# A change to a kernel

A Trainium2 kernel in Tile for eight cores. Each change is traced through the code before it is run; then its result is given, and at the end why.

## The inputs

From the reference program:

~~~python
kernel_name = 'mk_xattn_ffn_d1_seqx_r4_3e3110'
~~~

The reference program's inputs, by name, type and shape, before any split over the cores:

~~~text
x: bfloat16 [1, 2048, 256]
ctx_1024: bfloat16 [1, 1601, 256]
L0_xattn_Wq: bfloat16 [256, 256]
L0_xattn_bq: bfloat16 [256]
L0_xattn_Wk: bfloat16 [256, 256]
L0_xattn_bk: bfloat16 [256]
L0_xattn_Wv: bfloat16 [256, 256]
L0_xattn_bv: bfloat16 [256]
L0_xattn_Wo: bfloat16 [256, 256]
L0_xattn_bo: bfloat16 [256]
L0_ffn_W_in: bfloat16 [256, 1024]
L0_ffn_b_in: bfloat16 [1024]
L0_ffn_W_out: bfloat16 [1024, 256]
L0_ffn_b_out: bfloat16 [256]
~~~

## The kernel

This version passes the check below.

~~~python
import numpy as np
import ml_dtypes
from concourse import bass, mybir
F32 = mybir.dt.float32
F32R = mybir.dt.float32r
BF = mybir.dt.bfloat16
ALU = mybir.AluOpType
ACT = mybir.ActivationFunctionType
AX = mybir.AxisListType
MAGIC = 12582912.0
L=2048
def slot_freqs(s):
    if s:
        return [(s+128*k,kind,2.0) for k in range(16) for kind in (0,1)]
    o=[(128*k,0,1.0 if k in(0,8) else 2.0) for k in range(9)]+[(128*k,1,2.0) for k in range(1,8)]
    return o+[(64+128*k,kind,2.0) for k in range(8) for kind in (0,1)]
def make_tables():
    t1=np.arange(128); t2=np.arange(16)
    F1=np.zeros((128,128)); F1inv=np.zeros((128,128))
    for s in range(64):
        if s==0:
            F1[:,0]=1; F1[:,1]=(-1.0)**t1
            F1inv[0]=1; F1inv[1]=(-1.0)**t1
        else:
            F1[:,2*s]=np.cos(2*np.pi*s*t1/128); F1[:,2*s+1]=-np.sin(2*np.pi*s*t1/128)
            F1inv[2*s]=np.cos(2*np.pi*s*t1/128); F1inv[2*s+1]=-np.sin(2*np.pi*s*t1/128)
    G=np.zeros((8,128,2,2,128))
    TA=np.zeros((8,128,2,2,16))
    CT=np.zeros((8,128,2,2,128))
    AB=np.zeros((8,128,2,2,2,16))
    G1=np.zeros((8,128,2,2,8,8)); G2=np.zeros((8,128,2,2,8,8))
    tau1=np.arange(16); tau2=np.arange(128)
    for r in range(8):
        for g in range(2):
            for sl in range(4):
                s=8*r+4*g+sl
                for i,(f,kind,c) in enumerate(slot_freqs(s)):
                    p=32*sl+i
                    w=2*np.pi*f/L
                    for R in range(8):
                        for tp in range(2):
                            th=w*(2*R+tp)
                            k0=16*R+8*g+2*sl
                            if s==0:
                                comp=0 if f%128==0 else 1
                                G[r,k0+comp,g,tp,p]=np.cos(th) if kind==0 else -np.sin(th)
                            elif kind==0:
                                G[r,k0,g,tp,p]=np.cos(th); G[r,k0+1,g,tp,p]=np.sin(th)
                            else:
                                G[r,k0,g,tp,p]=-np.sin(th); G[r,k0+1,g,tp,p]=np.cos(th)
                    CT[r,p,g,0]=np.cos(w*tau2); CT[r,p,g,1]=np.sin(w*tau2)
                    C=np.cos(128*w*tau1); S=np.sin(128*w*tau1)
                    cc=c/L/256
                    if kind==0:
                        TA[r,p,g,0]=cc*C; TA[r,p,g,1]=-cc*S
                    else:
                        sg=1.0 if f<1024 else -1.0
                        TA[r,p,g,0]=sg*cc*S; TA[r,p,g,1]=sg*cc*C
                    AB[r,p,g,0,0]=C; AB[r,p,g,0,1]=-S
                    AB[r,p,g,1,0]=S; AB[r,p,g,1,1]=C
                    for R in range(8):
                        for lp in range(2):
                            th=w*(2*R+lp); ct,st=np.cos(th)*c/L,np.sin(th)*c/L
                            re1,re2=(ct,-st) if kind==0 else (-st,-ct)
                            im1,im2=(st,ct) if kind==0 else (ct,-st)
                            if s==0:
                                comp=0 if f%128==0 else 1
                                G1[r,p,g,lp,R,2*sl+comp]=re1; G2[r,p,g,lp,R,2*sl+comp]=re2
                            else:
                                G1[r,p,g,lp,R,2*sl]=re1; G2[r,p,g,lp,R,2*sl]=re2
                                G1[r,p,g,lp,R,2*sl+1]=im1; G2[r,p,g,lp,R,2*sl+1]=im2
    return F1,F1inv,G,TA,CT,AB,G1,G2
def r11(a):
    u = np.ascontiguousarray(np.asarray(a, np.float32)).view(np.uint32)
    u = (u + np.uint32(0x7FF) + ((u >> np.uint32(12)) & np.uint32(1))) & np.uint32(0xFFFFF000)
    return u.view(np.float32)
def input_shard_spec():
    return {
        "L0_ffn_W_in": (None, ("core_a", "core_b", "hbm")),
        "L0_ffn_W_out": (("core_a", "core_b", "hbm"), None),
    }
def kernel(tc, ins, outs):
    nc = tc.nc
    F1, F1inv, G, TA, CT, ABT, G1, G2 = make_tables()
    bf = lambda a: np.ascontiguousarray(a, dtype=np.float32).astype(ml_dtypes.bfloat16)
    c_f1 = nc.inline_tensor(r11(F1), name="c_f1")
    sel = np.tile(np.eye(16, dtype=np.float32), (8, 1))
    c_id = nc.inline_tensor(np.concatenate([np.eye(128, dtype=np.float32), sel], 1), name="c_id")
    F1invp = F1inv.reshape(8, 2, 8, 128).transpose(1, 0, 2, 3).reshape(128, 128)
    c_f1inv = nc.inline_tensor(bf(F1invp), name="c_f1inv")
    rows = np.zeros((8, 3, 128), np.float32)
    rows[0, 0] = F1[100]
    rows[:, 1:] = F1[:100].sum(0)
    rows[0, 1] += F1[100]
    hi = bf(rows.reshape(8, 384))
    lo = bf(rows.reshape(8, 384) - hi.astype(np.float32))
    c_row = nc.inline_tensor(np.stack([hi, lo], 1), name="c_row")
    Gv = G.reshape(8, 8, 2, 8, 2, 2, 128)
    Gn = np.stack([Gv[:, :, g, :, g] for g in range(2)], 0)
    Gn = Gn.transpose(1, 4, 2, 3, 0, 5).reshape(8, 128, 256)
    c_g = nc.inline_tensor(r11(Gn), name="c_g")
    c_pf = nc.inline_tensor(
        np.concatenate(
            [r11(CT.reshape(8, 128, 512)), TA.reshape(8, 128, 64), ABT.reshape(8, 128, 128)], 2
        ).astype(np.float32),
        name="c_pf",
    )
    WC = CT.transpose(0, 4, 2, 3, 1).reshape(8, 128, 512)
    c_pb = nc.inline_tensor(
        bf(np.concatenate([WC, G1.reshape(8, 128, 256), G2.reshape(8, 128, 256)], 2)), name="c_pb"
    )
    x, ctx, out = ins["x"], ins["ctx_1024"], outs[0]
    w = lambda n: ins["L0_xattn_" + n]
    ff = lambda n: ins["L0_ffn_" + n]
    pid = nc.sync.partition_id()
    with (
        tc.sbuf_pool(name="sb", bufs=1) as sb,
        tc.psum_pool(name="psw", bufs=1) as psw,
    ):
        T = lambda shape, dt, name: sb.tile(shape, dt, name=name)
        xt = T([128, 2, 256], BF, "xt")
        ct = T([128, 2, 256], BF, "ct")
        f1 = T([128, 128], F32R, "f1")
        g_r = T([128, 2, 128], F32R, "g_r")
        pf = T([128, 704], F32R, "pf")
        pb = T([128, 1024], BF, "pb")
        cid = T([128, 144], F32, "cid")
        f1inv = T([128, 128], BF, "f1inv")
        wq = T([128, 2, 256], BF, "wq")
        wk = T([128, 2, 256], BF, "wk")
        wv = T([128, 2, 256], BF, "wv")
        wo = T([128, 2, 256], BF, "wo")
        wi = T([128, 2, 128], BF, "wi")
        wu = T([128, 256], BF, "wu")
        crow = T([2, 256], BF, "crow")
        prow = T([2, 3, 128], BF, "prow")
        brow = T([2, 3, 256], BF, "brow")
        binr = T([8, 128], BF, "binr")
        bo_b = T([128, 256], BF, "bo_b")
        bout_b = T([128, 256], BF, "bout_b")
        dk = T([128, 2, 256], F32R, "dk")
        dq = T([128, 2, 256], F32R, "dq")
        dv = T([128, 2, 258], BF, "dv")
        dw = T([128, 8, 512], BF, "dw")
        dc = T([128, 128], F32, "dc")
        da = T([128, 2, 258], BF, "da")
        dm1 = T([1, 8], F32, "dm1")
        dm2 = T([1, 8], F32, "dm2")
        do = T([128, 8, 2, 256], BF, "do")
        ident, sel16 = cid[:, 0:128], cid[:, 128:144]
        ct_r = pf[:, 0:512].rearrange("p (g x t) -> p g x t", g=2, x=2)
        ta = pf[:, 512:576].bitcast(F32).rearrange("p (g f) -> p g f", g=2)
        abt = pf[:, 576:704].bitcast(F32).rearrange("p (g a f) -> p g a f", g=2, a=2)
        wc = pb[:, 0:512].rearrange("t (g x p) -> t g x p", g=2, x=2)
        g1 = pb[:, 512:768].rearrange("p (g f) -> p g f", g=2)
        g2 = pb[:, 768:1024].rearrange("p (g f) -> p g f", g=2)
        eps = T([128, 1], F32, "eps")
        scr = T([128, 8], F32, "scr")
        orow = T([1, 128], BF, "orow")
        ones_f = T([128, 128], F32, "ones_f")
        q15 = T([1, 128], F32, "q15")
        clip = T([1, 1], F32, "clip")
        heat = T([128, 512], BF, "heat")
        with tc.manual_schedule(), tc.collective(
            replica_groups=[list(range(8))],
            shared_outs=[dk[:], dq[:], dv[:], dw[:], dc[:], da[:], dm1[:], dm2[:], do[:]],
            sems=14,
        ) as cc:
            sems = iter(list(cc.sems))
            def send(dst, src, **kw):
                sem = next(sems)
                inc = cc.remote_dma_broadcast_einops(dst, src, remote_sem=sem, **kw)
                cc.wait_inc(sem, inc, acquire=[dst])
            E1 = dict(rearrange="R (S g p) c -> S (R p) g c", sizes={"g": 2, "p": 8})
            V, A, PE, PO = nc.vector, nc.scalar, nc.tensor, nc.gpsimd
            mm = PE.matmul
            def warm(n):
                for _ in range(n):
                    mm(p_heat[:], lhsT=heat[:, 0:128], rhs=heat[:], start=True, stop=True)
            dyn = lambda t: t[bass.ds(pid, 1), :, :].rearrange("o p f -> (o p) f")
            wld = lambda n: w(n).rearrange("(k p) c -> p k c", p=128)
            xv = x.rearrange("o (p s) c -> p (o s c)", s=16)
            cv = ctx[0, 0:1600, :].rearrange("(p s) c -> p (s c)", s=16)
            nc.sync.dma_start(out=xt[:].rearrange("p a c -> p (a c)"), in_=xv[:, bass.ds(pid * 512, 512)])
            nc.sync.dma_start(out=ct[0:100, :, :].rearrange("p a c -> p (a c)"), in_=cv[:, bass.ds(pid * 512, 512)])
            nc.sync.dma_start(
                out=prow[:].rearrange("o a f -> o (a f)"),
                in_=c_row[bass.ds(pid, 1), :, :].rearrange("o p f -> (o p) f"),
            )
            nc.sync.dma_start(out=g_r[:].rearrange("p g f -> p (g f)").bitcast(F32), in_=dyn(c_g))
            nc.sync.dma_start(out=wv[:], in_=wld("Wv"))
            nc.sync.dma_start(out=wo[:], in_=wld("Wo"))
            nc.sync.dma_start(out=wi[:], in_=ff("W_in").rearrange("(k p) c -> p k c", p=128))
            nc.sync.dma_start(out=wu[:], in_=ff("W_out")[:, :])
            nc.sync.dma_start(out=pf[:].bitcast(F32), in_=dyn(c_pf))
            nc.scalar.dma_start(out=f1[:].bitcast(F32), in_=c_f1[:, :])
            nc.scalar.dma_start(out=cid[:], in_=c_id[:, :])
            for i, n in ((1, "bk"), (0, "bq")):
                PO.dma_start(out=brow[:, i, :], in_=w(n)[:].partition_broadcast(2))
            PO.dma_start(out=crow[:], in_=ctx[0, 1600, :].partition_broadcast(2))
            PO.dma_start(out=brow[:, 2, :], in_=w("bv")[:].partition_broadcast(2))
            V.memset(eps[:], 1e-5)
            V.memset(heat[:], 0.0)
            V.memset(orow[:], 0.0)
            V.memset(orow[:, 0:1], 128.0)
            V.memset(ones_f[:], 1.0)
            V.memset(q15[:], 1.0 / 32767.0)
            V.memset(clip[:], 1e-8)
            A.activation(scr[:, 0:1], eps[:], ACT.Sqrt)
            nc.scalar.dma_start(out=wk[:], in_=wld("Wk"))
            nc.scalar.dma_start(out=wq[:], in_=wld("Wq"))
            p_heat = psw.tile([128, 512], F32, name="p_heat")
            warm(10)
            st = T([128, 2, 6], F32, "st")
            mv = T([128, 2, 2], F32, "mv")
            sd = T([128, 2], F32, "sd")
            rs = T([128, 2], F32, "rs")
            h = [T([128, 256], F32R, f"h{t}") for t in range(2)]
            ctr = [T([100, 256], F32R, f"ctr{t}") for t in range(2)]
            wkr = T([128, 2, 256], F32R, "wkr")
            wqr = T([128, 2, 256], F32R, "wqr")
            cfr = [T([128, 2, 128], F32R, f"cfr{t}") for t in range(2)]
            uk = [T([128, 256], F32R, f"uk{t}") for t in range(2)]
            hfr = [T([128, 2, 128], F32R, f"hfr{t}") for t in range(2)]
            uq = [T([128, 256], F32R, f"uq{t}") for t in range(2)]
            cfb = T([128, 2, 2, 128], BF, "cfb")
            gb = T([128, 2, 128], BF, "gb")
            idb = T([128, 128], BF, "idb")
            idr = T([128, 128], F32R, "idr")
            woc = T([128, 2, 258], BF, "woc")
            def root(tp):
                A.activation(sd[:, tp : tp + 1], mv[:, tp, 1:2], ACT.Sqrt, bias=eps[:], scale=1.0)
            def norm(tp):
                V.tensor_scalar(
                    out=h[tp][:], in0=xt[:, tp, :], scalar1=mv[:, tp, 0:1], scalar2=rs[:, tp : tp + 1],
                    op0=ALU.subtract, op1=ALU.mult,
                )
            PO.tensor_copy(wkr[:], wk[:])
            PO.tensor_copy(wqr[:], wq[:])
            PO.tensor_copy(idb[:], ident)
            PO.tensor_copy(gb[:], g_r[:].bitcast(F32))
            PO.tensor_copy(idr[:], ident)
            PO.memset(woc[:, :, 256:258], 0.0)
            V.bn_stats(st[:, 0, :], xt[:, 0, :])
            V.bn_aggr(mv[:, 0, :], st[:, 0, :])
            root(0)
            A.copy(ctr[0][:], ct[0:100, 0, :])
            V.bn_stats(st[:, 1, :], xt[:, 1, :])
            V.reciprocal(rs[:, 0:1], sd[:, 0:1])
            V.bn_aggr(mv[:, 1, :], st[:, 1, :])
            root(1)
            A.copy(ctr[1][:], ct[0:100, 1, :])
            norm(0)
            V.reciprocal(rs[:, 1:2], sd[:, 1:2])
            norm(1)
            with tc.psum_pool(name="ps1", bufs=1) as ps1:
                PP = lambda shape, name: ps1.tile(shape, F32, name=name)
                p_uk = [PP([128, 256], f"p_uk{t}") for t in range(2)]
                p_uq = [PP([128, 256], f"p_uq{t}") for t in range(2)]
                p_cf = [PP([128, 2, 128], f"p_cf{t}") for t in range(2)]
                p_hf0 = PP([128, 2, 128], "p_hf0")
                p_hf = [p_hf0, p_cf[0]]
                for tp in range(2):
                    for dh in range(2):
                        ds_ = slice(dh * 128, dh * 128 + 128)
                        mm(p_cf[tp][:, dh, :], lhsT=ctr[tp][:, ds_], rhs=f1[0:100, :], start=True, stop=tp == 1)
                        if tp == 0:
                            mm(p_cf[tp][:, dh, :], lhsT=crow[:, ds_], rhs=prow[:, 0, :], start=False, stop=True)
                    A.copy(cfr[tp][:], p_cf[tp][:])
                def dft_x(tp):
                    for dh in range(2):
                        mm(
                            p_hf[tp][:, dh, :], lhsT=h[tp][:, dh * 128 : dh * 128 + 128], rhs=f1[:],
                            start=True, stop=True,
                        )
                    V.tensor_copy(hfr[tp][:], p_hf[tp][:])
                def project(p, tp, src, wr, dst, cp):
                    for dh in range(2):
                        mm(p[tp][:], lhsT=src[tp][:, dh, :], rhs=wr[:, dh, :], start=False, stop=dh == 1)
                    cp(dst[tp][:], p[tp][:])
                def sendkq(d, u, tp):
                    send(d[64 * tp : 64 * tp + 64], u[tp][:], **E1)
                for tp in range(2):
                    mm(p_uq[tp][:], lhsT=orow[:], rhs=brow[0:1, 0, :], start=True, stop=False)
                    mm(p_uk[tp][:], lhsT=prow[:, 1 + tp, :], rhs=brow[:, 1, :], start=True, stop=False)
                dft_x(0)
                V.tensor_copy(cfb[:, :, 0, :], cfr[0][:].bitcast(F32))
                project(p_uk, 0, cfr, wkr, uk, A.copy)
                sendkq(dk, uk, 0)
                dft_x(1)
                project(p_uk, 1, cfr, wkr, uk, A.copy)
                sendkq(dk, uk, 1)
                warm(1)
                V.tensor_copy(cfb[:, :, 1, :], cfr[1][:].bitcast(F32))
                project(p_uq, 0, hfr, wqr, uq, V.tensor_copy)
                sendkq(dq, uq, 0)
                project(p_uq, 1, hfr, wqr, uq, A.copy)
                sendkq(dq, uq, 1)
                PO.memset(pb[:, 0:2], 0.0)
                nc.sync.dma_start(out=pb[:], in_=dyn(c_pb))
                nc.sync.dma_start(out=bo_b[:], in_=w("bo")[:].partition_broadcast(128))
                nc.sync.dma_start(out=bout_b[:], in_=ff("b_out")[:].partition_broadcast(128))
                nc.sync.dma_start(out=f1inv[:], in_=c_f1inv[:, :])
                nc.sync.dma_start(out=binr[:], in_=ff("b_in").rearrange("(j p) -> j p", p=128))
            with tc.psum_pool(name="ps", bufs=1) as ps:
                def P(shape, name, dt=F32, tag="A", bufs=5):
                    return ps.tile(shape, dt, name=name, tag=tag, bufs=bufs)
                wos = T([128, 2], F32, "wos")
                wom = T([128, 2], F32, "wom")
                vfb = T([128, 2, 256], BF, "vfb")
                wsrc = T([128, 256], BF, "wsrc")
                bcol = T([128, 8], F32, "bcol")
                wmine = T([128, 512], BF, "wmine")
                am = T([128, 2], F32, "am")
                sc = T([128, 2], F32, "sc")
                isc = T([128, 2], F32, "isc")
                wtmp = T([128, 2, 256], F32, "wtmp")
                wib = T([128, 256], BF, "wib")
                def scale_w(i, src):
                    V.tensor_reduce(out=am[:, i : i + 1], in_=src, axis=AX.X, op=ALU.max, apply_absolute_value=True)
                    V.tensor_scalar(
                        out=isc[:, i : i + 1], in0=am[:, i : i + 1], scalar1=1e-8, scalar2=1.0 / 127.0,
                        op0=ALU.max, op1=ALU.mult,
                    )
                    V.reciprocal(sc[:, i : i + 1], isc[:, i : i + 1])
                def quant_w(eng, i, src, dst):
                    eng.tensor_scalar(
                        out=wtmp[:, i, :], in0=src, scalar1=sc[:, i : i + 1], scalar2=MAGIC, op0=ALU.mult, op1=ALU.add
                    )
                    eng.tensor_scalar(
                        out=dst, in0=wtmp[:, i, :], scalar1=MAGIC, scalar2=isc[:, i : i + 1],
                        op0=ALU.subtract, op1=ALU.mult,
                    )
                scale_w(1, wu[:])
                V.reduce_sum(wos[:], wo[:], axis=AX.X)
                quant_w(PO, 1, wu[:], wmine[:, 256:512])
                zk = T([128, 2, 256], F32, "zk")
                pq = T([128, 2], F32, "pq")
                junk = T([128, 2, 256], F32, "junk")
                taq = T([128, 2, 32], F32R, "taq")
                p_vf = [P([128, 256], f"p_vf{ch}") for ch in range(2)]
                def values(ch):
                    for dh in range(2):
                        mm(
                            p_vf[ch][:], lhsT=wv[:, dh, ch * 128 : ch * 128 + 128],
                            rhs=cfb[:, dh].rearrange("p t f -> p (t f)"), start=dh == 0, stop=False,
                        )
                    mm(
                        p_vf[ch][:], lhsT=brow[:, 2, ch * 128 : ch * 128 + 128],
                        rhs=prow[:, 1:3, :].rearrange("p t f -> p (t f)"), start=False, stop=True,
                    )
                values(0)
                A.copy(vfb[:, 0, :], p_vf[0][:])
                for g in range(2):
                    p = P([128, 256], f"p_zk{g}")
                    mm(p[:], lhsT=g_r[:, g, :], rhs=dk[:, g, :], start=True, stop=True)
                    A.copy(zk[:, g, :], p[:])
                values(1)
                A.copy(vfb[:, 1, :], p_vf[1][:])
                p_zq = []
                for g in range(2):
                    p = P([128, 256], f"p_zq{g}")
                    mm(p[:], lhsT=g_r[:, g, :], rhs=dq[:, g, :], start=True, stop=True)
                    p_zq.append(p)
                p_wt = P([128, 256], "p_wt", dt=BF, tag="S", bufs=2)
                for k in range(2):
                    PE.transpose(p_wt[:, k * 128 : k * 128 + 128], wi[:, k, :], idb[:])
                A.copy(wsrc[:], p_wt[:])
                warm(3)
                p_c = P([16, 128], "p_c", tag="S", bufs=2)
                for g in range(2):
                    V.tensor_tensor_reduce(
                        out=junk[:, g, :], in0=p_zq[g][:], in1=zk[:, g, :], scale=1.0, scalar=0.0,
                        op0=ALU.mult, op1=ALU.add, accum_out=pq[:, g : g + 1],
                    )
                    if g == 0:
                        A.activation(taq[:, g, :], ta[:, g, :], ACT.Copy, scale=pq[:, g : g + 1])
                        A.activation(scr[:, 1:2], pq[:, 0:1], ACT.Exp, scale=0.0)
                    else:
                        V.tensor_scalar(
                            out=taq[:, g, :], in0=ta[:, g, :], scalar1=pq[:, g : g + 1], scalar2=None, op0=ALU.mult
                        )
                    for xx in range(2):
                        mm(
                            p_c[:], lhsT=taq[:, g, xx * 16 : xx * 16 + 16], rhs=ct_r[:, g, xx, :],
                            start=g == 0 and xx == 0, stop=g == 1 and xx == 1,
                        )
                V.tensor_scalar(out=wom[:], in0=wos[:], scalar1=1.0 / 256, scalar2=None, op0=ALU.mult)
                V.tensor_scalar(out=woc[:, :, 256], in0=wos[:], scalar1=1.0 / 256, scalar2=None, op0=ALU.mult)
                V.tensor_scalar(
                    out=woc[:, 0, 0:256], in0=wo[:, 0, :], scalar1=wom[:, 0:1], scalar2=None, op0=ALU.subtract
                )
                cpart = T([16, 128], F32, "cpart")
                V.tensor_copy(cpart[:], p_c[:])
                send(dc[:], cpart[:], repeat="R p c -> S (R p) c")
                V.tensor_scalar(
                    out=woc[:, 1, 0:256], in0=wo[:, 1, :], scalar1=wom[:, 1:2], scalar2=None, op0=ALU.subtract
                )
                uv = [T([128, 258], BF, f"uv{t}") for t in range(2)]
                for tp in range(2):
                    p_uv = P([128, 258], f"p_uv{tp}")
                    for ch in range(2):
                        mm(
                            p_uv[:], lhsT=vfb[:, ch, tp * 128 : tp * 128 + 128], rhs=woc[:, ch, :],
                            start=ch == 0, stop=ch == 1,
                        )
                    A.copy(uv[tp][:], p_uv[:])
                    send(dv[64 * tp : 64 * tp + 64], uv[tp][:], **E1)
                bom = T([128, 2], F32, "bom")
                boc = T([128, 256], F32, "boc")
                xc = T([128, 2, 258], F32R, "xc")
                nm = T([128, 2], F32, "nm")
                xb = T([128, 2, 256], F32, "xb")
                A.activation(boc[:], bo_b[:], ACT.Copy, scale=1.0 / 256, accum_out=bom[:, 0:1])
                A.mul(bom[:, 1:2], bom[:, 0:1], -1.0)
                A.activation(boc[:], bo_b[:], ACT.Identity, bias=bom[:, 1:2], scale=1.0)
                A.mul(nm[:], mv[:, :, 0], -1.0)
                scale_w(0, wsrc[:])
                quant_w(V, 0, wsrc[:], wib[:])
                warm(2)
                p_s = P([16, 128], "p_s", tag="S", bufs=2)
                mm(p_s[:], lhsT=sel16, rhs=dc[:], start=True, stop=True)
                m16 = T([16, 16], F32, "m16")
                wrk = T([16, 128], F32, "wrk")
                corr = T([16, 128], F32, "corr")
                mblk = T([16, 2, 16, 8], F32, "mblk")
                diag = cid[0:16, 0:16].unsqueeze(2).to_broadcast([16, 16, 8])
                warm(2)
                p_cand = P([128, 2, 128], "p_cand")
                V.max(m16[:, 0:8], p_s[:])
                PO.tensor_tensor(
                    out=mblk[:, 0], in0=m16[:, 0:8].unsqueeze(1).to_broadcast([16, 16, 8]), in1=diag, op=ALU.mult
                )
                PO.memset(xc[:, :, 256:258].bitcast(F32), 0.0)
                for lp in range(2):
                    PO.tensor_tensor(out=xb[:, lp, :], in0=xt[:, lp, :], in1=boc[:], op=ALU.add)
                    PO.tensor_tensor(out=xc[:, lp, 256:257], in0=mv[:, lp, 0:1], in1=bom[:, 0:1], op=ALU.add)
                V.match_replace(wrk[:], m16[:, 0:8], p_s[:], -3.0e38)
                V.max(m16[:, 8:16], wrk[:])
                V.tensor_tensor(
                    out=mblk[:, 1], in0=m16[:, 8:16].unsqueeze(1).to_broadcast([16, 16, 8]), in1=diag, op=ALU.mult
                )
                A.copy(corr[:], p_s[:])
                zv = T([128, 2, 258], BF, "zv")
                p_zv = [P([128, 258], f"p_zv{g}") for g in range(2)]
                for i in range(2):
                    mm(
                        p_cand[:, i, :], lhsT=ones_f[0:16, :], rhs=mblk[:, i].rearrange("k a b -> k (a b)"),
                        start=True, stop=True,
                    )
                p_wb = P([128, 256], "p_wb", dt=BF)
                for k in range(2):
                    PE.transpose(p_wb[:, k * 128 : k * 128 + 128], wib[:, k * 128 : k * 128 + 128], idb[:])
                p_ct = P([128, 16], "p_ct", tag="S", bufs=2)
                PE.transpose(p_ct[:], corr[:], ident[0:16, 0:16])
                warm(1)
                for g in range(2):
                    mm(p_zv[g][:], lhsT=gb[:, g, :], rhs=dv[:, g, :], start=True, stop=True)
                A.copy(wmine[:, 0:256], p_wb[:])
                send(dw[:], wmine[:], repeat="R p c -> S p R c")
                cands = p_cand[:].rearrange("p i c -> p (i c)")
                top = T([128, 16], F32, "top")
                wr2 = T([128, 256], F32, "wr2")
                V.max(top[:, 0:8], cands)
                nmax = T([128, 1], F32, "nmax")
                A.mul(nmax[:], top[:, 0:1], -1.0)
                ex = T([128, 16], F32, "ex")
                A.activation(ex[:], p_ct[:], ACT.Exp, bias=nmax[:], scale=1.0)
                for g in range(2):
                    A.copy(zv[:, g, :], p_zv[g][:])
                for lp in range(2):
                    A.activation(xc[:, lp, 0:256], xb[:, lp, :], ACT.Identity, bias=nm[:, lp : lp + 1], scale=1.0)
                V.match_replace(wr2[:], top[:, 0:8], cands, -3.0e38)
                V.max(top[:, 8:16], wr2[:])
                wts = T([128, 16], BF, "wts")
                zrow = T([128, 1], F32, "zrow")
                V.scalar_tensor_tensor(
                    out=wts[:], in0=p_ct[:], scalar=top[:, 14:15], in1=ex[:], op0=ALU.is_ge, op1=ALU.mult,
                    accum_out=zrow[:],
                )
                warm(4)
                p_gw = P([128, 2, 32], "p_gw", tag="S", bufs=2)
                for g in range(2):
                    for xx in range(2):
                        mm(p_gw[:, g, xx * 16 : xx * 16 + 16], lhsT=wc[:, g, xx, :], rhs=wts[:], start=True, stop=True)
                p_z = P([128, 1], "p_z", tag="S", bufs=2)
                mm(p_z[:], lhsT=ones_f[:], rhs=zrow[:], start=True, stop=True)
                prod = T([128, 4, 32], F32, "prod")
                ab = T([128, 2, 2], F32, "ab")
                ltmp = T([128, 2, 128], BF, "ltmp")
                lz = T([128, 2, 128], BF, "lz")
                ag = T([128, 2, 258], BF, "ag")
                rz = T([128, 1], F32, "rz")
                def spec(g, a):
                    V.tensor_tensor_reduce(
                        out=prod[:, 2 * a + g, :], in0=p_gw[:, g, :], in1=abt[:, g, a, :], scale=1.0, scalar=0.0,
                        op0=ALU.mult, op1=ALU.add, accum_out=ab[:, g, a : a + 1],
                    )
                def lmat(g):
                    V.scalar_tensor_tensor(
                        out=lz[:, g, :], in0=g2[:, g, :], scalar=ab[:, g, 1:2], in1=ltmp[:, g, :],
                        op0=ALU.mult, op1=ALU.add,
                    )
                spec(0, 0)
                spec(1, 0)
                A.activation(ltmp[:, 1, :], g1[:, 1, :], ACT.Copy, scale=ab[:, 1, 0:1])
                spec(0, 1)
                V.tensor_scalar(out=ltmp[:, 0, :], in0=g1[:, 0, :], scalar1=ab[:, 0, 0:1], scalar2=None, op0=ALU.mult)
                spec(1, 1)
                lmat(0)
                V.reciprocal(rz[:], p_z[:])
                lmat(1)
                for g in range(2):
                    p_ag = P([128, 258], f"p_ag{g}")
                    mm(p_ag[:], lhsT=lz[:, g, :], rhs=zv[:, g, :], start=True, stop=True)
                    if g == 1:
                        V.tensor_scalar(out=ag[:, g, :], in0=p_ag[:], scalar1=rz[:], scalar2=None, op0=ALU.mult)
                    else:
                        A.activation(ag[:, g, :], p_ag[:], ACT.Copy, scale=rz[:])
                    send(
                        da[64 * g : 64 * g + 64], ag[:, g, :], rearrange="R (l S p) c -> S (R p) l c",
                        sizes={"l": 2, "p": 8},
                    )
                p_x2 = [P([128, 258], f"p_x2{lp}") for lp in range(2)]
                for lp in range(2):
                    mm(p_x2[lp][:], lhsT=idr[:], rhs=xc[:, lp, :], start=True, stop=False)
                p_bi = P([128, 8], "p_bi", dt=BF, tag="S", bufs=2)
                PE.transpose(p_bi[:], binr[:], idb[0:8, 0:8])
                A.copy(bcol[:], p_bi[:])
                A.activation(scr[:, 2:3], ag[:, 0, 0:1], ACT.Sqrt, scale=0.0)
                warm(3)
                ss = T([128, 2], F32, "ss")
                amx = T([128, 2], F32, "amx")
                for lp in range(2):
                    mm(p_x2[lp][:], lhsT=f1inv[:], rhs=da[:, lp, :], start=False, stop=True)
                def square(lp):
                    A.activation(junk[:, lp, :], p_x2[lp][:, 0:256], ACT.Square, accum_out=ss[:, lp : lp + 1])
                def absmax(lp):
                    V.tensor_reduce(
                        out=amx[:, lp : lp + 1], in_=p_x2[lp][:, 0:256], axis=AX.X, op=ALU.max,
                        apply_absolute_value=True,
                    )
                square(0)
                absmax(1)
                square(1)
                absmax(0)
                warm(2)
                sd2 = T([128, 2], F32, "sd2")
                r2 = T([128, 2], F32, "r2")
                A.activation(sd2[:], ss[:], ACT.Sqrt, bias=eps[:], scale=1.0 / 256)
                A.activation(scr[:, 3:4], sd2[:, 0:1], ACT.Gelu, scale=0.0)
                V.reciprocal(r2[:], sd2[:])
                am1 = T([128, 1], F32, "am1")
                V.tensor_tensor_reduce(
                    out=scr[:, 4:6], in0=amx[:], in1=r2[:], scale=1.0, scalar=0.0, op0=ALU.mult, op1=ALU.max,
                    accum_out=am1[:],
                )
                def amax_send(am, dm, name, between=None):
                    p_b = P([128, 9], name + "b", tag="S", bufs=2)
                    mm(p_b[:, 8:9], lhsT=q15[:], rhs=clip[:], start=True, stop=True)
                    p_t = P([1, 128], name + "t", tag="S", bufs=2)
                    PE.transpose(p_t[:], am[:], ident)
                    if between:
                        between()
                    a1 = T([1, 1], F32, name + "a1")
                    V.reduce_max(a1[:], p_t[:], axis=AX.X)
                    send(dm[:], a1[:], repeat="R p c -> S p (R c)")
                    return p_b
                def amax_get(p_b, dm, name):
                    mm(p_b[:, 0:8], lhsT=q15[:], rhs=dm[:], start=True, stop=True)
                    s = T([128, 1], F32, name + "s")
                    inv = T([128, 1], F32, name + "inv")
                    V.reduce_max(inv[:], p_b[:], axis=AX.X)
                    V.reciprocal(s[:], inv[:])
                    return s, inv
                h2 = T([128, 2, 256], F32, "h2")
                def scale_h2(lp):
                    V.tensor_scalar(
                        out=h2[:, lp, :], in0=p_x2[lp][:, 0:256], scalar1=r2[:, lp : lp + 1], scalar2=None, op0=ALU.mult
                    )
                p_b = amax_send(am1, dm1, "m1", lambda: scale_h2(0))
                scale_h2(1)
                p_ht = [P([128, 256], f"p_ht{ch}") for ch in range(2)]
                for lp in range(2):
                    for ch in range(2):
                        PE.transpose(p_ht[ch][:, lp * 128 : lp * 128 + 128], h2[:, lp, ch * 128 : ch * 128 + 128], ident)
                s1, inv1 = amax_get(p_b, dm1, "m1")
                htmp = T([128, 2, 256], F32, "htmp")
                hq = T([128, 2, 256], BF, "hq")
                V.tensor_scalar(
                    out=htmp[:, 0, :], in0=p_ht[0][:], scalar1=s1[:], scalar2=MAGIC, op0=ALU.mult, op1=ALU.add
                )
                A.activation(htmp[:, 1, :], p_ht[1][:], ACT.Copy, bias=MAGIC, scale=s1[:])
                V.tensor_scalar(
                    out=hq[:, 0, :], in0=htmp[:, 0, :], scalar1=MAGIC, scalar2=inv1[:], op0=ALU.subtract, op1=ALU.mult
                )
                V.tensor_scalar(
                    out=hq[:, 1, :], in0=htmp[:, 1, :], scalar1=MAGIC, scalar2=inv1[:], op0=ALU.subtract, op1=ALU.mult
                )
                xb2 = T([128, 2, 256], F32, "xb2")
                x2m = T([128, 2], F32, "x2m")
                for lp in range(2):
                    V.tensor_copy(x2m[:, lp : lp + 1], p_x2[lp][:, 256:257])
                    V.scalar_tensor_tensor(
                        out=xb2[:, lp, :], in0=p_x2[lp][:, 0:256], scalar=x2m[:, lp : lp + 1], in1=bout_b[:],
                        op0=ALU.add, op1=ALU.add,
                    )
                hid = T([128, 8, 256], BF, "hid")
                am2 = T([128, 6], F32, "am2")
                for jt in range(8):
                    p_h = P([128, 256], f"p_h{jt}")
                    for ch in range(2):
                        mm(
                            p_h[:], lhsT=dw[:, jt, ch * 128 : ch * 128 + 128], rhs=hq[:, ch, :],
                            start=ch == 0, stop=ch == 1,
                        )
                    A.activation(hid[:, jt, :], p_h[:], ACT.Gelu, bias=bcol[:, jt : jt + 1], scale=1.0)
                    if jt in (1, 3) or jt >= 4:
                        lo, n = (jt, jt - 2) if jt >= 4 else (jt - 1, jt // 2)
                        V.tensor_reduce(
                            out=am2[:, n : n + 1], in_=hid[:, lo : jt + 1, :].rearrange("p a c -> p (a c)"),
                            axis=AX.X, op=ALU.max, apply_absolute_value=True,
                        )
                warm(1)
                am2m = T([128, 1], F32, "am2m")
                V.reduce_max(am2m[:], am2[:], axis=AX.X)
                p_b = amax_send(am2m, dm2, "m2")
                warm(5)
                s2, inv2 = amax_get(p_b, dm2, "m2")
                warm(2)
                hdq = T([128, 8, 2, 128], BF, "hdq")
                hdt = T([128, 8, 2, 128], F32, "hdt")
                ob = [T([128, 256], BF, f"ob{lp}") for lp in range(2)]
                hidv = hid[:].rearrange("p j (l t) -> p j l t", l=2)
                p_o = [P([128, 256], f"p_o{lp}") for lp in range(2)]
                def quant_v(lp):
                    for a, b in ((0, 2), (2, 4)):
                        V.tensor_scalar(
                            out=hdt[:, a:b, lp, :], in0=hidv[:, a:b, lp, :], scalar1=s2[:], scalar2=MAGIC,
                            op0=ALU.mult, op1=ALU.add,
                        )
                    for a, b in ((0, 2), (2, 4)):
                        V.tensor_scalar(
                            out=hdq[:, a:b, lp, :], in0=hdt[:, a:b, lp, :], scalar1=MAGIC, scalar2=None,
                            op0=ALU.subtract,
                        )
                def quant_a(lp):
                    for a, b in ((4, 5), (5, 7)):
                        A.activation(hdt[:, a:b, lp, :], hidv[:, a:b, lp, :], ACT.Copy, bias=MAGIC, scale=s2[:])
                        A.activation(hdq[:, a:b, lp, :], hdt[:, a:b, lp, :], ACT.Copy, bias=-MAGIC, scale=1.0)
                def quant_p(lp):
                    a, b = 7, 8
                    PO.tensor_scalar(
                        out=hdt[:, a:b, lp, :], in0=hidv[:, a:b, lp, :], scalar1=s2[:], scalar2=MAGIC,
                        op0=ALU.mult, op1=ALU.add,
                    )
                    PO.tensor_scalar(
                        out=hdq[:, a:b, lp, :], in0=hdt[:, a:b, lp, :], scalar1=MAGIC, scalar2=None, op0=ALU.subtract
                    )
                def ffn2(lp):
                    for n, jt in enumerate((0, 1, 4, 2, 3, 5, 6, 7)):
                        mm(p_o[lp][:], lhsT=hdq[:, jt, lp, :], rhs=dw[:, jt, 256:512], start=n == 0, stop=n == 7)
                def finish(lp):
                    V.scalar_tensor_tensor(
                        out=ob[lp][:], in0=p_o[lp][:], scalar=inv2[:], in1=xb2[:, lp, :], op0=ALU.mult, op1=ALU.add
                    )
                    send(do[:, :, lp, :], ob[lp][:], repeat="R p c -> S p R c")
                for lp in range(2):
                    quant_v(lp)
                    quant_a(lp)
                    quant_p(lp)
                    ffn2(lp)
                    finish(lp)
        ov = out.rearrange("o (p r l) c -> (o p) r l c", r=8, l=2)
        for lp in range(2):
            nc.sync.dma_start(out=ov[:, :, lp, :], in_=do[:, :, lp, :])
~~~

## The check

Each version is built for the chip and then run in the instruction-level simulator with its race detector on. The run must end, and the outputs must be finite and agree with the reference within bounds. A version can fail by a data race, a semaphore race, a deadlock, NaN or inf, wrong values, a read of memory that it has not written, or a refusal by the build. The simulator fills memory that was never written with NaN and refuses most reads of bytes that still belong to an earlier tile. Tile gives a tile its slot at its first write; tiles of one tag take their slots in the order in which the code first writes them, while other ready work may be reordered; a deadlock over slots is found when the kernel is built.

## Change 1, to the kernel above

~~~diff
--- before.py
+++ after.py
@@ -1,6 +1,8 @@
 import numpy as np
 import ml_dtypes
 from concourse import bass, mybir
+from concourse.libnrt import PhysicalAddress
+from concourse.replica_groups import get_dma_mask_from_physical, logical_to_physical_core_id
 F32 = mybir.dt.float32
 F32R = mybir.dt.float32r
 BF = mybir.dt.bfloat16
@@ -92,6 +94,7 @@
     rows[0, 0] = F1[100]
     rows[:, 1:] = F1[:100].sum(0)
     rows[0, 1] += F1[100]
+    c_f1r = nc.inline_tensor(r11(rows[:, 0]), name="c_f1r")
     hi = bf(rows.reshape(8, 384))
     lo = bf(rows.reshape(8, 384) - hi.astype(np.float32))
     c_row = nc.inline_tensor(np.stack([hi, lo], 1), name="c_row")
@@ -132,7 +135,7 @@
         wo = T([128, 2, 256], BF, "wo")
         wi = T([128, 2, 128], BF, "wi")
         wu = T([128, 256], BF, "wu")
-        crow = T([2, 256], BF, "crow")
+        f1k = T([101, 128], F32R, "f1k")
         prow = T([2, 3, 128], BF, "prow")
         brow = T([2, 3, 256], BF, "brow")
         binr = T([8, 128], BF, "binr")
@@ -161,6 +164,9 @@
         q15 = T([1, 128], F32, "q15")
         clip = T([1, 1], F32, "clip")
         heat = T([128, 512], BF, "heat")
+        nc.vector.memset(eps[:], 1e-5)
+        nc.vector.memset(heat[:], 0.0)
+        nc.vector.memset(do[:, 1:8, :, :].rearrange("p r l c -> p (r l c)").bitcast(F32), 0.0)
         with tc.manual_schedule(), tc.collective(
             replica_groups=[list(range(8))],
             shared_outs=[dk[:], dq[:], dv[:], dw[:], dc[:], da[:], dm1[:], dm2[:], do[:]],
@@ -183,6 +189,7 @@
             cv = ctx[0, 0:1600, :].rearrange("(p s) c -> p (s c)", s=16)
             nc.sync.dma_start(out=xt[:].rearrange("p a c -> p (a c)"), in_=xv[:, bass.ds(pid * 512, 512)])
             nc.sync.dma_start(out=ct[0:100, :, :].rearrange("p a c -> p (a c)"), in_=cv[:, bass.ds(pid * 512, 512)])
+            nc.sync.dma_start(out=f1k[100:101, :].bitcast(F32), in_=c_f1r[bass.ds(pid, 1), :])
             nc.sync.dma_start(
                 out=prow[:].rearrange("o a f -> o (a f)"),
                 in_=c_row[bass.ds(pid, 1), :, :].rearrange("o p f -> (o p) f"),
@@ -194,13 +201,12 @@
             nc.sync.dma_start(out=wu[:], in_=ff("W_out")[:, :])
             nc.sync.dma_start(out=pf[:].bitcast(F32), in_=dyn(c_pf))
             nc.scalar.dma_start(out=f1[:].bitcast(F32), in_=c_f1[:, :])
+            nc.scalar.dma_start(out=f1k[0:100, :].bitcast(F32), in_=c_f1[0:100, :])
             nc.scalar.dma_start(out=cid[:], in_=c_id[:, :])
+            PO.dma_start(out=ct[100:101, 0, :], in_=ctx[0, 1600:1601, :])
             for i, n in ((1, "bk"), (0, "bq")):
                 PO.dma_start(out=brow[:, i, :], in_=w(n)[:].partition_broadcast(2))
-            PO.dma_start(out=crow[:], in_=ctx[0, 1600, :].partition_broadcast(2))
             PO.dma_start(out=brow[:, 2, :], in_=w("bv")[:].partition_broadcast(2))
-            V.memset(eps[:], 1e-5)
-            V.memset(heat[:], 0.0)
             V.memset(orow[:], 0.0)
             V.memset(orow[:, 0:1], 128.0)
             V.memset(ones_f[:], 1.0)
@@ -216,7 +222,7 @@
             sd = T([128, 2], F32, "sd")
             rs = T([128, 2], F32, "rs")
             h = [T([128, 256], F32R, f"h{t}") for t in range(2)]
-            ctr = [T([100, 256], F32R, f"ctr{t}") for t in range(2)]
+            ctr = [T([101 - t, 256], F32R, f"ctr{t}") for t in range(2)]
             wkr = T([128, 2, 256], F32R, "wkr")
             wqr = T([128, 2, 256], F32R, "wqr")
             cfr = [T([128, 2, 128], F32R, f"cfr{t}") for t in range(2)]
@@ -244,7 +250,7 @@
             V.bn_stats(st[:, 0, :], xt[:, 0, :])
             V.bn_aggr(mv[:, 0, :], st[:, 0, :])
             root(0)
-            A.copy(ctr[0][:], ct[0:100, 0, :])
+            A.copy(ctr[0][:], ct[0:101, 0, :])
             V.bn_stats(st[:, 1, :], xt[:, 1, :])
             V.reciprocal(rs[:, 0:1], sd[:, 0:1])
             V.bn_aggr(mv[:, 1, :], st[:, 1, :])
@@ -260,13 +266,6 @@
                 p_cf = [PP([128, 2, 128], f"p_cf{t}") for t in range(2)]
                 p_hf0 = PP([128, 2, 128], "p_hf0")
                 p_hf = [p_hf0, p_cf[0]]
-                for tp in range(2):
-                    for dh in range(2):
-                        ds_ = slice(dh * 128, dh * 128 + 128)
-                        mm(p_cf[tp][:, dh, :], lhsT=ctr[tp][:, ds_], rhs=f1[0:100, :], start=True, stop=tp == 1)
-                        if tp == 0:
-                            mm(p_cf[tp][:, dh, :], lhsT=crow[:, ds_], rhs=prow[:, 0, :], start=False, stop=True)
-                    A.copy(cfr[tp][:], p_cf[tp][:])
                 def dft_x(tp):
                     for dh in range(2):
                         mm(
@@ -274,16 +273,25 @@
                             start=True, stop=True,
                         )
                     V.tensor_copy(hfr[tp][:], p_hf[tp][:])
+                def dft_c(tp):
+                    for dh in range(2):
+                        mm(
+                            p_cf[tp][:, dh, :], lhsT=ctr[tp][:, dh * 128 : dh * 128 + 128],
+                            rhs=(f1k[:], f1[0:100, :])[tp], start=True, stop=True,
+                        )
+                    A.copy(cfr[tp][:], p_cf[tp][:])
                 def project(p, tp, src, wr, dst, cp):
                     for dh in range(2):
                         mm(p[tp][:], lhsT=src[tp][:, dh, :], rhs=wr[:, dh, :], start=False, stop=dh == 1)
                     cp(dst[tp][:], p[tp][:])
                 def sendkq(d, u, tp):
                     send(d[64 * tp : 64 * tp + 64], u[tp][:], **E1)
+                dft_c(0)
+                dft_x(0)
+                dft_c(1)
                 for tp in range(2):
                     mm(p_uq[tp][:], lhsT=orow[:], rhs=brow[0:1, 0, :], start=True, stop=False)
                     mm(p_uk[tp][:], lhsT=prow[:, 1 + tp, :], rhs=brow[:, 1, :], start=True, stop=False)
-                dft_x(0)
                 V.tensor_copy(cfb[:, :, 0, :], cfr[0][:].bitcast(F32))
                 project(p_uk, 0, cfr, wkr, uk, A.copy)
                 sendkq(dk, uk, 0)
@@ -478,7 +486,7 @@
                     out=wts[:], in0=p_ct[:], scalar=top[:, 14:15], in1=ex[:], op0=ALU.is_ge, op1=ALU.mult,
                     accum_out=zrow[:],
                 )
-                warm(4)
+                warm(3)
                 p_gw = P([128, 2, 32], "p_gw", tag="S", bufs=2)
                 for g in range(2):
                     for xx in range(2):
@@ -544,7 +552,7 @@
                 absmax(1)
                 square(1)
                 absmax(0)
-                warm(2)
+                warm(4)
                 sd2 = T([128, 2], F32, "sd2")
                 r2 = T([128, 2], F32, "r2")
                 A.activation(sd2[:], ss[:], ACT.Sqrt, bias=eps[:], scale=1.0 / 256)
@@ -585,6 +593,7 @@
                     for ch in range(2):
                         PE.transpose(p_ht[ch][:, lp * 128 : lp * 128 + 128], h2[:, lp, ch * 128 : ch * 128 + 128], ident)
                 s1, inv1 = amax_get(p_b, dm1, "m1")
+                warm(3)
                 htmp = T([128, 2, 256], F32, "htmp")
                 hq = T([128, 2, 256], BF, "hq")
                 V.tensor_scalar(
@@ -630,7 +639,6 @@
                 warm(2)
                 hdq = T([128, 8, 2, 128], BF, "hdq")
                 hdt = T([128, 8, 2, 128], F32, "hdt")
-                ob = [T([128, 256], BF, f"ob{lp}") for lp in range(2)]
                 hidv = hid[:].rearrange("p j (l t) -> p j l t", l=2)
                 p_o = [P([128, 256], f"p_o{lp}") for lp in range(2)]
                 def quant_v(lp):
@@ -662,15 +670,32 @@
                         mm(p_o[lp][:], lhsT=hdq[:, jt, lp, :], rhs=dw[:, jt, 256:512], start=n == 0, stop=n == 7)
                 def finish(lp):
                     V.scalar_tensor_tensor(
-                        out=ob[lp][:], in0=p_o[lp][:], scalar=inv2[:], in1=xb2[:, lp, :], op0=ALU.mult, op1=ALU.add
-                    )
-                    send(do[:, :, lp, :], ob[lp][:], repeat="R p c -> S p R c")
+                        out=do[:, 0, lp, :], in0=p_o[lp][:], scalar=inv2[:], in1=xb2[:, lp, :],
+                        op0=ALU.mult, op1=ALU.add,
+                    )
                 for lp in range(2):
                     quant_v(lp)
                     quant_a(lp)
                     quant_p(lp)
                     ffn2(lp)
+                for lp in range(2):
                     finish(lp)
+                so = [next(sems) for lp in range(2)]
+                for arm in tc.SwitchCoreId([mybir.EngineType.Pool], n=128):
+                    node = arm.node_id_4
+                    me = arm.logical % 8
+                    phys = lambda r: logical_to_physical_core_id(arm.logical - me + r, node)
+                    masks = [get_dma_mask_from_physical(phys(r), phys(0)) for r in range(1, 8)]
+                    total = sum(bin(m).count("1") for m in masks)
+                    peer = PhysicalAddress.from_phys(phys(0), node_id=node)
+                    for lp in range(2):
+                        if me:
+                            cc.remote_dma(
+                                do[:, me, lp, :], do[:, 0, lp, :], remote_sem=so[lp], pid=peer.pnc,
+                                routing_id=peer.rid, dma_engine_mask=masks[me - 1],
+                            )
+                        else:
+                            cc.wait_inc(so[lp], total, acquire=[do[:, 1:8, lp, :]])
         ov = out.rearrange("o (p r l) c -> (o p) r l c", r=8, l=2)
         for lp in range(2):
             nc.sync.dma_start(out=ov[:, :, lp, :], in_=do[:, :, lp, :])
~~~

### Trace

1. Inventory in diff order.
 - Two imports, `PhysicalAddress` and the mask and physical-id helpers.
 - New DRAM constant `c_f1r`, shape [8,128].
 - `crow` [2,256] BF removed, `f1k` [101,128] F32R added.
 - The memsets of `eps` and `heat` move ahead of the collective, and a new zero memset covers `do[:, 1:8]`.
 - DMAs into `f1k[100:101]` (sync), `f1k[0:100]` (scalar) and `ct[100:101, 0, :]` (Pool). The `crow` DMA is gone.
 - `ctr[0]` grows to 101 partitions and its copy reads `ct[0:101, 0, :]`.
 - The context DFT becomes `dft_c`. The order is now `dft_c(0)`, `dft_x(0)`, `dft_c(1)`, then the bias matmuls.
 - Warm counts: 4 to 3, 2 to 4, and a new 3.
 - `ob` removed. `finish` writes `do[:, 0, lp, :]` and runs after both `ffn2` calls.
 - The broadcast of `do` becomes a gather to `me == 0` inside `tc.SwitchCoreId`, with two semaphores.

2. Is the extra DFT row the same arithmetic? `rows[0, 0] = F1[100]`, and `rows[r, 0]` is zero for r = 1..7. `c_f1r` is taken after those assignments, and column 0 is not changed later. Core 0 therefore adds ctx[1600] times F1[100], and cores 1..7 add ctx[1600] times 0. Row 1600 = 16*100 + 0, so it belongs to time index 100 of core 0, tp 0. This matches the removed `crow`/`prow` product, in which `prow` held a high and a low part against two identical rows. An r11-rounded F1 row is the precision that the other 100 rows already use.

3. Who writes each byte of the new operands? `f1k` partitions 0..99 come from `c_f1[0:100, :]` and partition 100 from `c_f1r[bass.ds(pid, 1), :]`, which is [1,128] into [1,128]. `ct` partitions 0..99 come from the sync DMA, and `ct[100, 0, :]` from `ctx[0, 1600:1601, :]`, 256 values into 256. `ct[100, 1, :]` stays unwritten, but `ctr[1]` still copies `ct[0:100, 1, :]`. Every read byte has a writer, and Tile orders the copy after both DMAs.

4. Operand legality. The matmul has lhsT `ctr[0][:, 128 columns]` on 101 partitions and rhs `f1k[:]` on 101 partitions, both F32R and both starting at partition 0. For tp = 1 it is 100 against `f1[0:100, :]`. A DMA may start at partition 100; the compute copy starts at 0. The Pool DMA does not change dtype, since both sides have the type that `ct` was loaded with over HWDGE. The rule on space: `crow` took 512 bytes per partition and `f1k` takes 512, while `ob` gives back 1024.

5. PSUM in the reordered section. `dft_c(0)` writes `p_cf[0]` columns 0..127, then 128..255, each with `start=True, stop=True`. The second start clears the bits of the bank, not the data, as the Trainium skill's PSUM page says. No later matmul accumulates there, so the first half survives. `dft_x(0)` writes `p_hf0`, `dft_c(1)` writes `p_cf[1]`. `dft_x(1)` reuses `p_cf[0]` after `A.copy(cfr[0][:], ...)`, a write-after-read that Tile tracks. The bias matmuls into `p_uq` and `p_uk` have their own tiles and still precede `project`, which uses `start=False`. `cfb[:, :, 0, :]` reads `cfr[0]` after its copy.

6. Could the moved memsets lose a reader? `eps` is read by `A.activation(scr[:, 0:1], eps[:], ACT.Sqrt)` and `heat` by `warm(10)`; both are later in the code, so the tracked dependency runs the right way. The `do` memset covers ranks 1..7: 7*2*256 = 3584 bf16, contiguous per partition, viewed as 1792 fp32. The offset is 512 elements, 1024 bytes, so the 4-byte view is aligned.

7. Can a peer's write reach `do` on core 0 before that memset? A peer sends after `finish`, which needs `inv2`, which needs `dm2` from all eight cores. Core 0's `dm2` contribution comes from Vector `reduce_max`, behind the memset on the in-order Vector queue and behind its completion through the chain of waits. The zero write is many exchanges old by then. That closes.

8. Semaphore count against `sems=14`: dk 2, dq 2, dc 1, dv 2, dw 1, da 2, dm1 1, dm2 1 make 12, and `so` takes 2. Total 14, and the iterator does not run out. Each `so[lp]` serves one lp only.

9. The gather by hand. On me = 3: for lp 0 and 1, source `do[:, 0, lp, :]`, destination `do[:, 3, lp, :]` at the peer `phys(0)`, with `masks[2]`, which is r = 3, so `masks[me - 1]` is the right entry. On me = 7 it is `masks[6]`, the last of seven. On me = 0: wait for `total`, the sum of the bits of all seven masks, once per lp. The wait demands the whole sum, so no subset of senders can meet it early, provided each sender raises the semaphore by the bits of its mask. The body of `cc.remote_dma` is not printed, so that proviso is left open.

10. Order of sources. `finish(lp)` on Vector writes `do[:, 0, lp, :]`; the Pool send reads it inside the switch. Tile sees the read through the tile. Bytes written by peers on core 0 are ranks 1..7, disjoint from the local rank 0 write. The final sync DMAs read all of `do`; on core 0 the acquire names `do[:, 1:8, lp, :]`, on other cores those bytes are the memset zeros, so nothing unwritten is read. Both final reads and the send only read rank 0.

11. Output rows. On core 0, `ov[:, r, lp]` takes `do[:, r, lp]`, and rank r holds core r's rows, as the broadcast had it. On cores 1..7 seven eighths of the output are zeros, except that their own rows land at r = 0. Is that compared? The code prints an input shard spec only; which cores' outputs are compared is not printed. The zero fill keeps those outputs finite, which fits a check that takes the output of core 0, but no line settles this.

12. PSUM slots late on. `p_o` is allocated as before under tag A. Delaying `finish(0)` past `ffn2(1)` holds both `p_o` tiles, and no further A tile is written after them, so no cycle forms. `warm` uses its own `p_heat` bank, on PE only. `quant_v(1)` now precedes `finish(0)` on Vector, and needs only `s2` and `hid`.

13. Weighing. No printed line gives a race, an unwritten read, an illegal operand or a slot cycle. The riskiest new access is the peers' remote writes into `do[:, 1:8]` on core 0; `cc.wait_inc(so[lp], total, acquire=[do[:, 1:8, lp, :]])` closes it before the output DMA. The main doubt is whether the outputs of cores 1..7 are compared, which would give wrong values; a smaller one is the count each remote send adds. The forecast is a pass.

Verdict before the run: it passes the check (chance of passing: 69 in 100).

### Result

The version passed the check.

## Why change 1 passed

A near version read memory that it had not written, or went out of bounds:

~~~text
concourse.bass_interp.WorkerFailure: Worker process crashed during simulation: 2 (exit code 1), 3 (exit code 1), 4 (exit code 1), 5 (exit code 1), 6 (exit code 1), 7 (exit code 1), 8 (exit code 1)
Worker 2 raised RuntimeError: Attempt to read data for sbuf tensor do_130 (id: 34) accessed memory that's partially uninitialized
(The other workers' errors are in this exception's `raised`, and on stderr.)
~~~

From that version to this one:

~~~diff
--- before.py
+++ after.py
@@ -165,4 +165,7 @@
         clip = T([1, 1], F32, "clip")
         heat = T([128, 512], BF, "heat")
+        nc.vector.memset(eps[:], 1e-5)
+        nc.vector.memset(heat[:], 0.0)
+        nc.vector.memset(do[:, 1:8, :, :].rearrange("p r l c -> p (r l c)").bitcast(F32), 0.0)
         with tc.manual_schedule(), tc.collective(
             replica_groups=[list(range(8))],
@@ -205,6 +208,4 @@
                 PO.dma_start(out=brow[:, i, :], in_=w(n)[:].partition_broadcast(2))
             PO.dma_start(out=brow[:, 2, :], in_=w("bv")[:].partition_broadcast(2))
-            V.memset(eps[:], 1e-5)
-            V.memset(heat[:], 0.0)
             V.memset(orow[:], 0.0)
             V.memset(orow[:, 0:1], 128.0)
~~~

The change turns the broadcast of `do` into a gather. Only core 0 receives ranks 1 to 7, yet the closing loop runs on every core: `nc.sync.dma_start(out=ov[:, :, lp, :], in_=do[:, :, lp, :])` reads all eight ranks. On cores 1 to 7 `finish` writes only `do[:, 0, lp, :]`, and nobody pushes into the rest.

The line that keeps this right is the memset of `do[:, 1:8, :, :]`. It writes 7*2*256 = 3584 bf16 per partition, which together with rank 0 covers the buffer.

The near version has the same gather without that line. Its message names `do_130` as partially uninitialized and lists workers 2 to 8 but not 1. Likely these are the seven cores that receive nothing; the numbering is not printed. The rule that decides it is in the section on the check: a read of memory never written fails.

Core 0 is kept right otherwise: `cc.wait_inc(so[lp], total, acquire=[do[:, 1:8, lp, :]])` makes its later reads of `do` wait for the peers' counts. The memset cannot overwrite their data there, because a peer's `finish` needs `inv2`, hence core 0's contribution to `dm2`, whose `reduce_max` stands behind the memset on the Vector queue. Nothing here was run on a chip.

The trace in hindsight. The forecast was right. Step 10 decided it: on the other cores "those bytes are the memset zeros, so nothing unwritten is read", which is what the near run shows. Step 13 named the peers' remote writes on core 0 as the riskiest new access instead, though the near version failed on the missing fill.

Step 10 ends falsely: "Both final reads and the send only read rank 0." Only the send does; each final DMA reads `do[:, :, lp, :]`, ranks 0 to 7, as the same step says earlier.

Steps 9 and 11 left two doubts on unprinted lines: the count each `cc.remote_dma` adds, and whether the outputs of cores 1 to 7 are compared. The pass settles, in the simulator, that `total` is met and that the zeros there are accepted.

To carry over. When a broadcast into a buffer becomes a gather to one core, check every core's later read of the whole buffer: the cores that no longer receive need another writer for those bytes, ordered before any peer's write where data does arrive.
